# A change to a kernel

A Trainium2 kernel in raw Bass. Each change is traced through the code before it is run; then its result is given, and at the end why.

## The inputs

From the reference program:

~~~python
kernel_name = 'mk_gps_d1_gnn_r8_9b73bc'
~~~

The reference program's inputs, by name, type and shape:

~~~text
x: float32 [1250, 512]
src: int32 [21250]
dst: int32 [21250]
L0_gnn_gate_W: float32 [512, 4]
L0_gnn_gate_b: float32 [4]
L0_gnn_Wl: float32 [4, 2, 512, 512]
L0_gnn_bl: float32 [4, 2, 512]
L0_gnn_Wr: float32 [4, 2, 512, 512]
L0_mix_w_qkv: float32 [512, 1536]
L0_mix_w_out: float32 [512, 512]
L0_mix_b_out: float32 [512]
L0_ffn_gate_w: float32 [16, 512]
L0_ffn_expert_bias: float32 [16]
L0_ffn_shared_gate_up: float32 [1024, 512]
L0_ffn_shared_down: float32 [512, 512]
L0_ffn_expert_gate_up: float32 [16, 1024, 512]
L0_ffn_expert_down: float32 [16, 512, 512]
~~~

## The kernel

This version passes the check below. Parts that the changes do not touch are left out, as marked.

~~~python
import math
from contextlib import ExitStack
import concourse.bass as bass
from concourse import mybir
from concourse.alu_op_type import AluOpType as ALU
F32, F32R, BF16 = mybir.dt.float32, mybir.dt.float32r, mybir.dt.bfloat16
I16, I32, U32 = mybir.dt.int16, mybir.dt.int32, mybir.dt.uint32
ACT = mybir.ActivationFunctionType
AX = mybir.AxisListType
P = 128
N, D, E = 1250, 512, 21250
NT = math.ceil(N / P)
NP = NT * P
LAST = N - (NT - 1) * P
KD = D // P
# ... lines 16 to 18 left out
ET = math.ceil(E / P)
EFULL = E // P
ETAIL = E - EFULL * P
WIN = 32
NW = NP // WIN
VISITS = 6
LONG = 3 * NW
ETP = ET + VISITS
KEY = NP + WIN
WC = NT * WIN
# ... lines 29 to 32 left out
O_AFTER = {5: 0, 6: 1, 7: 2, 9: 3, 10: 4, 11: 5}
DEN = 72
# ... lines 35 to 42 stand in the diff
HP = 4
VW = 130
NE, TOPK, FF = 16, 3, 512
GU = 2 * FF
ROUTED = (TOPK * N + NE * P) // P
TILES = NT + ROUTED
ROW = 528
# ... lines 50 to 56 stand in the diff
LIVE_OF, LIVE_N = NE + 1, 2 * NE + 1
def program(nc, x, src, dst, gate_w, gate_b, wl, bl, wr, w_qkv, w_out, b_out, ffn_gate, ffn_bias,
# ... lines 59 to 61 left out
    def at(name, shape, dtype, offset):
# ... lines 63 to 65 left out
    def here(name, shape, dtype):
        n = size[dtype]
        for s in shape[1:]:
            n *= s
        t = at(name, shape, dtype, place[0])
        place[0] += (n + 31) // 32 * 32
        assert base + place[0] <= nc.sbuf_usable_end, (name, place[0])
        return t
    ident = here("ident", [P, P], F32)
    valid = here("valid", [P, NT], F32)
    coef = here("coef", [P, NT, GE], F32)
    inv_nat = here("inv_nat", [P, NT], F32)
    stats = here("stats", [P, NT, 6], F32)
# ... lines 79 to 85 stand in the diff
    pref4 = here("pref4", [P, NT, GE], F32)
    fill = here("fill", [P, ROW], F32)
    place[0] = X0 = (place[0] + 255) // 256 * 256
# ... lines 89 to 95 stand in the diff
    V0 = place[0]
    V = here("V", [P, NT, HP, VW], F32)
    QT = here("QT", [P, KD, NP], F32)
    W0 = place[0]
    WQKV = here("WQKV", [P, KD, 3 * D], F32)
    WO = [at(f"WO{s}", [P, KD, D], t, W0 + m * KD * D * 4)
# ... lines 102 to 131 left out
    ok = here("ok", [NW, 3, ET], F32)
    it_t = here("it_t", [NW, 2, ET], F32)
    lohi = here("lohi", [NW, 5], F32)
    row_f = here("row_f", [1, 3 * NW], F32)
    row_d = here("row_d", [1, NW], F32)
    place[0] = X0
# ... lines 138 to 143 stand in the diff
    AT0 = X0 + NT * D * 4 * 2 + KD * NP * 4
    place[0] = AT0
    hs = [[here(f"hs{s}{i}", [P, KD, P], F32R) for s in ("XH", "XL", "AH", "AL")] for i in range(2)]
    agt = [here(f"agt{s}", [P, KD, P], F32R) for s in "HL"]
# ... lines 148 to 150 left out
    XN_H = at("XN_H", [P, NT, D], F32R, R0)
# ... lines 152 to 171 left out
    aconv_low = here("aconv_low", [P, NT, P], F32R)
    aconv = [here(f"aconv{i}", [P, NT, P], F32R) for i in range(2)]
    upper4 = here("upper4", [P, P], F32)
    ones4 = here("ones4", [P, P], F32)
    cnt4 = here("cnt4", [P, 6, GE], F32)
# ... lines 177 to 183 stand in the diff
    ht = [here(f"ht{s}", [P, KD, P], F32R) for s in "HL"]
    GUW = [here(f"GUW{s}", [P, 2, KD, GU], F32R) for s in "HL"]
    DNW = [here(f"DNW{s}", [P, 2, KD, D], F32R) for s in "HL"]
    raw = here("raw", [P, WB, D], F32)
# ... lines 188 to 199 left out
    XR = here("XR", [P, NT, ROW], F32)
# ... lines 201 to 223 left out
    which = here("which", [P, 2, NE, NE], F32)
    upper = here("upper", [P, P], F32)
    ones2 = here("ones2", [P, P], F32)
    B = [ctx.enter_context(nc.psum_tensor(f"B{i}", [P, 512], F32)) for i in range(8)]
    counts = nc.dram_tensor("counts", [ROWS, AROW], F32, kind="Internal").ap()
    hidden = nc.dram_tensor("hidden", [ROWS, D], F32, kind="Internal").ap()
    chosen_ids = nc.dram_tensor("chosen_ids", [(GTILES + 2) * P, 16], U32, kind="Internal").ap()
    slots = nc.dram_tensor("slots", [(TILES + 1) * P, ROW], F32, kind="Internal").ap()
    def sem(name):
        return ctx.enter_context(nc.semaphore(name))
    ready = {n: sem(n) for n in (
# ... lines 235 to 238 left out
        "at_pe", "den_pe", "den_done", "at_factor", "at_whole", "at_h", "at_done", "wo_h", "wo_l", "o_pe", "o_done", "mix_setup",
# ... lines 240 to 248 stand in the diff
        "prep_pe", "prep_h", "prep_l", "xg_in", "xt_tpe", "xt_h", "xt_l", "gate_pe", "up_pe",
        "sig_done", "hid_done", "h_tpe", "ht_h", "ht_l", "dn_pe", "y_done", "y_added", "y_free", "meta_done",
        "t_chain", "xg_read", "waited",
    )}
    x_in = [sem(f"x_in{i}") for i in range(NT // X_TILES + 1)]
    t_out = [sem(f"t_out{i}") for i in range(2)]
    raw_in = [sem(f"raw_in{i}") for i in range(WB // RB)]
    S = ready
    block = ctx.enter_context(nc.Block())
    def cols(n):
        return slice(n * P, (n + 1) * P)
    def wait_first(eng, name, value):
        eng.wait_ge(S[name], value)
        eng.sem_inc(S["waited"], 1)
# ... lines 263 to 269 left out
    def tile_counter(eng, name):
        count = eng.alloc_register(name)
        eng.reg_mov(count, 0)
        return count
    def tiles_before(eng, count, e):
        return eng.snap(count, min_val=e, max_val=GTILES - GE + e)
    def chosen_tiles(eng, count, e, n, tile, between=lambda: None):
        tile(tiles_before(eng, count, e), True)
        eng.reg_add(count, count, 1)
        between()
        with eng.If(n > 1):
# ... lines 281 to 288 stand in the diff
    def bank4(b):
        return B[b][:, :].rearrange("p (k n) -> p k n", k=KD)
    def live_experts(eng):
        return eng.value_load(nt_i[0:1, LIVE_N:LIVE_N + 1], min_val=TOPK, max_val=NE)
# ... lines 293 to 310 left out
    def _(sp):
# ... lines 312 to 315 left out
        sp.dma_start(X[0:LAST, NT - 1, :], x[(NT - 1) * P:N, :]).then_inc(x_in[-1], 16)
# ... lines 317 to 322 left out
                         t[EFULL * P:E].rearrange("(t p) -> t p", t=1)).then_inc(S["edge_in"], 16)
# ... lines 324 to 330 stand in the diff
            n = min(per, TILES + 1 - t)
# ... lines 332 to 336 left out
        def first_weights(e):
            for k, t in ((0, wr), (KD, wl)):
                sp.dma_start(W1R[:, k:k + KD, :], t[e, 0].rearrange("(k p) n -> p k n", p=P)).then_inc(S["w1_in"], 16)
        def second_weights(e):
            for k, t in ((0, wr), (KD, wl)):
# ... lines 342 to 348 stand in the diff
        sp.dma_start(out[(NT - 1) * P:N, :], X[0:LAST, NT - 1, :]).then_inc(S["x_out"], 16)
        sp.wait_ge(S["gm_made"], 1)
        row_bias(b1, 0, 0, "b1_in")
        row_bias(b2, 0, 1, "b2_in")
        sp.dma_start(chosen_ids.rearrange("(t p) c -> p t c", p=P), padid[:, :].unsqueeze(1).to_broadcast([P, GTILES + 2, 16]))\
# ... lines 354 to 360 stand in the diff
            for i in range(NT):
                sp.wait_ge(S["t_done"], e * NT + i + 1)
                if i == 0 and e > 0:
                    s, _ = tiles_of(sp, e)
                    wait_first(sp, "ow_in", s * 16)
                sp.dma_start(hidden[i * P:(i + 1) * P, :], tr[i % 2][:, :]).then_inc(t_out[i % 2], 16)
# ... lines 367 to 381 left out
        wait_first(sp, "ar_in", tiles_of(sp, GE - 1)[0] * 16 + 48)
        for r in range(WB // RB):
            w = sh_gu[r * RB * P:(r + 1) * RB * P, :] if r < 2 else sh_dn
            sp.dma_start(raw[:, r * RB:(r + 1) * RB, :], w.rearrange("(q p) d -> p q d", p=P)).then_inc(raw_in[r], 16)
        made = tiles_made(sp)
# ... lines 387 to 393 stand in the diff
        wait_first(sp, "y2_added", early * 16 + 16)
        for t0 in range(0, NT - 1, X_TILES):
            if t0 == X_TILES:
                wait_first(sp, "y2_added", made * 16 + 16)
            sp.dma_start(X[:, t0:t0 + X_TILES, :],
                         out[t0 * P:(t0 + X_TILES) * P, :].rearrange("(t p) d -> p t d", p=P)).then_inc(x_in[t0 // X_TILES], 16)
        sp.wait_ge(S["x_zero"], 2)
        sp.dma_start(X[0:LAST, NT - 1, :], out[(NT - 1) * P:N, :]).then_inc(x_in[-1], 16)
# ... lines 402 to 408 left out
        def next_rows():
# ... lines 410 to 412 left out
            sp.dma_start(xg[:, :], slots[bass.ds(g * P + P, P), :]).then_inc(S["xg_in"], 16)
# ... lines 414 to 422 left out
        for r in range(WB // RB):
            sp.wait_ge(S["prep_pe"], WB + (r + 1) * RB)
            raw_blocks(chosen, r)
        live_n = live_experts(sp)
        with sp.Fori(1, live_n - 1) as e:
# ... lines 428 to 430 left out
            for r in range(WB // RB):
                sp.wait_ge(S["prep_pe"], e * WB + (WB + (r + 1) * RB))
# ... lines 433 to 441 left out
    def _(pool):
        done = [0]
        def link(ins):
            done[0] += 1
            ins.then_inc(S["pool_chain"], 1)
            pool.wait_ge(S["pool_chain"], done[0])
# ... lines 448 to 454 left out
        link(pool.affine_select(out=ident[:, :], in_=ident[:, :], compare_op=ALU.not_equal, fill=1.0,
                                base=0, pattern=[[-1, P]], channel_multiplier=1))
        link(pool.memset(valid[:, :], 1.0))
        link(pool.affine_select(out=valid[:, :], in_=valid[:, :], compare_op=ALU.is_ge, fill=0.0,
                                base=N - 1, pattern=[[-P, NT]], channel_multiplier=-1))
# ... lines 460 to 488 left out
        link(pool.affine_select(out=heads[:, :, :, :], in_=heads[:, :, :, :], compare_op=ALU.is_ge, fill=0.0,
                                base=0, pattern=[[32 * P // 2, 3], [P, HP], [1, P]], channel_multiplier=-P // 2))
        link(pool.affine_select(out=heads[:, :, :, :], in_=heads[:, :, :, :], compare_op=ALU.is_ge, fill=0.0,
                                base=P // 2 - 1, pattern=[[-32 * P // 2, 3], [-P, HP], [-1, P]],
                                channel_multiplier=P // 2))
        pool.sem_inc(S["mix_setup"], 1)
        pool.wait_ge(S["o_pe"], NT)
        pool.wait_ge(S["at_ready"], 1)
# ... lines 497 to 500 left out
        link(pool.memset(upper4[:, :], 1.0))
# ... lines 502 to 508 stand in the diff
            for k in range(GSEL):
                pool.indirect_dma_start(
                    out=chosen_ids, out_offset=bass.IndirectOffsetOnAxis(ap=sl4_u[0:r, k, i:i + 1], axis=0),
# ... lines 512 to 516 left out
        def take(which, g):
            pool.tensor_copy(idx[which][:, :], gs[:, bass.ds(g, 1), 0]).then_inc(S["g_idx"], 1)
        def row_counts():
            pool.indirect_dma_start(
                out=arow[:, :], out_offset=None, in_=counts,
                in_offset=bass.IndirectOffsetOnAxis(ap=idx[0][:, 0:1], axis=0)).then_inc(S["ar_in"], 16)
        pool.wait_ge(S["gs_in"], 16)
        pool.wait_ge(S["x_out"], 32)
# ... lines 525 to 537 left out
        def own_rows(g, taken, stored=None):
            wait_first(pool, "owt_pe", g + 1)
            take(1, g)
            if stored is not None:
                for t in t_out:
                    pool.wait_ge(t, stored)
            wait_first(pool, "g_idx", taken)
            pool.indirect_dma_start(
# ... lines 546 to 557 stand in the diff
        row_counts()
        count = tile_counter(pool, "pool_chosen")
        for e in range(GE):
            _, n = tiles_of(pool, e)
            g = tiles_before(pool, count, e)
# ... lines 563 to 591 left out
        link(pool.affine_select(out=upper[:, :], in_=upper[:, :], compare_op=ALU.is_gt, fill=0.0,
                                base=0, pattern=[[1, P]], channel_multiplier=-1))
# ... lines 594 to 637 left out
        add_rows(pool.snap(tile_no, min_val=NT + TOPK, max_val=TILES))
    @block.scalar
    def _(act):
# ... lines 641 to 643 left out
        for i in range(NT):
            act.wait_ge(S["xt_pe"], i + 1)
            act.activation(XT[:, :, cols(i)], B[i % 2][:, :].rearrange("p (k n) -> p k n", k=KD),
                           ACT.Copy).then_inc(S["xt_done"], 1)
# ... lines 648 to 654 stand in the diff
            act.wait_ge(S["ft_relu"], n + 1)
# ... lines 656 to 666 left out
        for i in range(NT):
# ... lines 668 to 676 left out
            act.activation(V[:, i, :, 0:P], B[4 + i % 2][:, :].rearrange("p (h m) -> p h m", h=HP),
                           ACT.Copy).then_inc(S["v_done"], 1)
            window_pair(PAIR_AFTER_V[i])
        def at_high(n):
            (c, w), h = CHUNKS[n // HP], n % HP
            act.wait_ge(S["at_whole"], n + 1)
            act.activation(QH[:, h, c:c + w], expo[n % 3][:, 0:w], ACT.Copy).then_inc(S["at_h"], 1)
        act.wait_ge(S["wqkv_in"], 32)
        act.activation(WO[1][:, :, :], WO[0][:, :, :], ACT.Copy).then_inc(S["wo_h"], 1)
        window_pair(PAIR_AFTER_DEN)
        act.wait_ge(S["kv_pe"], HP)
        for n in range(NT):
            act.activation(XN_H[:, n, :], XN[:, n, :], ACT.Copy).then_inc(S["xn_h"], 1)
        for n in range(12):
# ... lines 691 to 694 left out
            act.activation(expo[n % 3][:, 0:w], B[2 + n % 2][:, 0:w], ACT.Copy).then_inc(S["at_factor"], 1)
# ... lines 696 to 698 left out
        def w1_high(e, k):
            act.wait_ge(S["w1_in"], e * 32 + 32)
            act.activation(W1[0][:, k, :], W1R[:, k, :], ACT.Copy).then_inc(S["w1_h"], 1)
        def w2_high(e, k):
            act.wait_ge(S["w2_in"], e * 32 + 32)
            act.activation(W2[0][:, k, :], W2R[:, k, :], ACT.Copy).then_inc(S["w2_h"], 1)
        def rows_high(u):
            if u >= 2:
                act.wait_ge(S["l1_pe"], u - 1)
            i = u % NT
# ... lines 709 to 732 stand in the diff
                act.wait_ge(S["ar_made"], NT)
# ... lines 734 to 737 left out
            if i >= 2:
# ... lines 739 to 779 stand in the diff
            act.activation(dest, bank4(PREP_BANKS[q % PRING]), ACT.Copy).then_inc(S["prep_h"], 1)
# ... lines 781 to 786 left out
        def logits_out(i):
            act.wait_ge(S["f_lg"], i + 1)
            act.activation(lgT[:, cols(i)], B[5][0:NE, 0:P], ACT.Copy).then_inc(S["f_lgdone"], 1)
        for i in range(NT):
# ... lines 791 to 795 left out
            act.activation(xft[i % 2][:, :, :], bank4(i % 2), ACT.Copy).then_inc(S["xt_done"], 1)
# ... lines 797 to 800 left out
        act.activation(xt[0][:, :, :], bank4(2), ACT.Copy).then_inc(S["xt_h"], 1)
# ... lines 802 to 804 left out
        def xt_high(n):
            act.wait_ge(S["xt_tpe"], n)
            act.activation(xt[0][:, :, :], bank4(2), ACT.Copy).then_inc(S["xt_h"], 1)
# ... lines 808 to 810 left out
        def rows(g):
# ... lines 812 to 814 left out
            act.activation(y[:, :], B[5][:, :], ACT.Copy, scale=y_gate[:, 0:1]).then_inc(S["y_done"], 1)
        def tile(e, first, shared_next=None):
            g = act.snap(tile_no, min_val=0, max_val=TILES - 1)
            par = (e + 1) & 1 if first else None
            def blocks(*qs):
                for q in qs if first else ():
                    wait_first(act, "prep_pe", e * WB + (WB + q + 1))
# ... lines 822 to 825 left out
                    act.activation(dest.rearrange("p o k n -> p (o k) n"), bank4(PREP_BANKS[q % PRING]),
                                   ACT.Copy).then_inc(S["prep_h"], 1)
# ... lines 828 to 834 left out
            act.activation(ht[0][:, :, :], bank4(2), ACT.Copy).then_inc(S["ht_h"], 1)
            act.reg_add(tile_no, tile_no, 1)
        experts(act, tile)
        rows(act.snap(tile_no, min_val=NT + TOPK, max_val=TILES))
    @block.vector
    def _(dve):
        done = [0]
        def link(ins):
            done[0] += 1
            ins.then_inc(S["chain"], 1)
            dve.wait_ge(S["chain"], done[0])
        def normalise_groups():
# ... lines 847 to 858 left out
            def rows(c):
# ... lines 860 to 935 left out
        def one_hots(slot, v, tile_col, window):
            dve.tensor_scalar(low1[:, slot, v, :], iota_low[:, :], lowT[:, tile_col], None, ALU.is_equal)
            return dve.tensor_scalar(key1[:, slot, v, :], iota_key[:, :], keyT[:, tile_col],
                                     neg_win[:, window], ALU.subtract, ALU.is_equal)
        def hot_pair(p):
            for w in (2 * p, 2 * p + 1):
# ... lines 942 to 944 left out
                for v in range(VISITS):
                    one_hots(w % 2, v, bass.ds(lo + v, 1), slice(w, w + 1)).then_inc(S["hot_ready"], 1)
# ... lines 947 to 1012 left out
        long = dve.value_load(bounds_i[0:1, LONG:LONG + 1], min_val=0, max_val=ETP)
        def windows_done():
            dve.wait_ge(S["win_done"], NW)
# ... lines 1016 to 1034 stand in the diff
            link(dve.memset(pref4[:, 0, :], 0.0))
            for i in range(1, NT):
# ... lines 1037 to 1039 left out
        def residual(i):
# ... lines 1041 to 1045 left out
            dve.tensor_tensor(X[:, i, :], X[:, i, :], B[4 + i % 2][:, :], ALU.add).then_inc(S["o_done"], 1)
# ... lines 1047 to 1065 left out
                gating[i]()
        def low_counts(i):
# ... lines 1068 to 1074 stand in the diff
        def w1_low(e, k):
            dve.wait_ge(S["w1_h"], e * K2 + k + 1)
            rest(W1[1][:, k, :], W1R[:, k, :], W1[0][:, k, :]).then_inc(S["w1_l"], 1)
        def w2_low(e, k):
            dve.wait_ge(S["w2_h"], e * K2 + k + 1)
            rest(W2[1][:, k, :], W2R[:, k, :], W2[0][:, k, :]).then_inc(S["w2_l"], 1)
        def rows_low(u):
# ... lines 1082 to 1084 left out
            rest(hs[i % 2][3][:, :, :], AXT[:, :, cols(i)], hs[i % 2][2][:, :, :]).then_inc(S["hs_l"], 1)
        def rows_out(i):
            dve.wait_ge(S["ag_tpe"], i + 1)
            dve.tensor_copy(AXT[:, :, cols(i)], bank4(i % 2)).then_inc(S["ag_done"], 1)
        def chosen_slots():
# ... lines 1090 to 1106 left out
            for k in range(GSEL):
                link(dve.tensor_tensor(tmp4[:, :, :], rank4[:, :, :], pick4[:, k, :, :], ALU.mult))
                link(dve.tensor_reduce(sl4[:, k, :], tmp4[:, :, :], AX.X, ALU.add))
# ... lines 1110 to 1128 stand in the diff
            dve.tensor_copy(rows[:, INV:INV + 1], inv_nat[:, i:i + 1])
            link(dve.tensor_copy(rows[:, COEF:COEF + GE], coef[:, i, :]))
            dve.sem_inc(S["ar_made"], 1)
# ... lines 1132 to 1141 left out
        dve.sem_inc(S["ep_read"], 1)
# ... lines 1143 to 1162 stand in the diff
            dve.wait_ge(S["b2_in"], 16 * (e + 1))
# ... lines 1164 to 1166 left out
        count = tile_counter(dve, "dve_chosen")
        for e in range(GE):
# ... lines 1169 to 1174 stand in the diff
                if u >= 2:
                    dve.wait_ge(t_out[i % 2], 16 * ((NT + u) // 2))
# ... lines 1177 to 1180 left out
                dve.wait_ge(S["gh_done"], u + 1)
# ... lines 1182 to 1195 stand in the diff
                dve.wait_ge(S["g_chain"], g * 2 + 2)
# ... lines 1197 to 1206 stand in the diff
            def next_weights():
# ... lines 1208 to 1214 stand in the diff
        for q in range(WB):
            dve.wait_ge(S["prep_h"], q + 1)
            pair = [w[:, 0, :, cols(q)] for w in GUW] if q < GU // P else [w[:, 0, :, cols(q - GU // P)] for w in DNW]
            low_part(pair[1], pair[0], bank4(PREP_BANKS[q % PRING]), "prep_l")
# ... lines 1219 to 1222 left out
        def gates(n, c, shared=None):
            def row(c0, c1):
# ... lines 1225 to 1249 left out
        def tile(e, first, shared_next=None):
# ... lines 1251 to 1253 left out
            def blocks(*qs):
                for q in qs if first else ():
                    dve.wait_ge(S["prep_h"], e * WB + (WB + q + 1))
# ... lines 1257 to 1314 left out
        def place():
            dve.wait_ge(S["f_rank"], 1)
            counts = B[3][:, NT * NE:(NT + 1) * NE]
# ... lines 1318 to 1349 left out
        gates(dve.snap(routed, min_val=TOPK + 1, max_val=ROUTED + 1), g * STEPS + STEPS - 1)
    @block.tensor
    def _(pe):
        def product(bank, pairs, start=True, stop=True):
# ... lines 1354 to 1445 left out
        def output_rows(i):
# ... lines 1447 to 1449 left out
            if i >= 2:
                pe.wait_ge(S["o_done"], i - 1)
# ... lines 1452 to 1465 left out
        long = pe.value_load(bounds_i[0:1, LONG:LONG + 1], min_val=0, max_val=ETP)
        with pe.If(long > 0):
            more = pe.alloc_register("pe_more")
            pe.reg_mov(more, 1)
            with pe.Fori(0, NW) as w:
                at = pe.value_load(bounds_i[0:1, bass.ds(w + NW, 1)], min_val=VISITS, max_val=ETP - 1)
                end = pe.value_load(bounds_i[0:1, bass.ds(w + 2 * NW, 1)], min_val=VISITS, max_val=ETP - 1)
                with pe.If(end > at):
                    with pe.Fori(at, end):
                        pe.wait_ge(S["lhot_ready"], pe.snap(more, min_val=1, max_val=NW * ET))
                        pe.matmul(B[6][:, 0:WC], low1[:, 0, 0, :], key1[:, 0, 0, :], start=True, stop=True)\
                            .then_inc(S["long_pe"], 1)
# ... lines 1478 to 1501 stand in the diff
                for m, part in enumerate((high, low)):
                    last = pe.matmul(bank, counts[:, a, :], part[:, a, :], start=not begun and a == 0 and m == 0,
                                     stop=stop and a == NT - 1 and m == 1, skip_group_check=True)
            return last
        def low_summed(bank, counts, high):
            for a in range(NT):
                last = pe.matmul(bank, counts[:, a, :], high[:, a, :], start=False, stop=False, skip_group_check=True)
            return last
        def transpose_rows_out(i):
# ... lines 1511 to 1513 left out
            for k in range(KD):
                last = pe.transpose(B[i % 2][:, cols(k)], tr[i % 2][:, cols(k)], ident[:, :])
            last.then_inc(S["ag_tpe"], 1)
# ... lines 1517 to 1526 stand in the diff
                pe.wait_ge(S["o_done"], NT - 1)
# ... lines 1528 to 1543 stand in the diff
                pe.wait_ge(S["gm_made"], 1)
# ... lines 1545 to 1550 left out
        def first_layer(e, i):
# ... lines 1552 to 1557 left out
            rows = hs[i % 2]
            for k in range(K2):
                if i == 0:
                    pe.wait_ge(S["w1_l"], e * K2 + k + 1)
# ... lines 1562 to 1571 left out
        def summed_product(g, e):
            pe.wait_ge(S["w2_l"], e * K2 + K2)
            pe.wait_ge(S["ep_read"], g + 1)
            pe.wait_ge(S["agt_l"], g + 1)
            second_layer(agt, KD, False)
        def own_product(g):
            pe.wait_ge(S["owt_l"], g + 2)
            second_layer(owt, 0, True).then_inc(S["pr_pe"], 1)
        def own_transposed(g):
            pe.wait_ge(S["ow_in"], g * 16 + 16)
# ... lines 1582 to 1607 stand in the diff
                    pe.wait_ge(S["t_done"], e * NT + NT - 1)
                def rows_there(a):
                    if first:
                        pe.wait_ge(S["gl_done"], e * NT + a + 1)
# ... lines 1612 to 1635 stand in the diff
            last.then_inc(S["prep_pe"], 1)
# ... lines 1637 to 1644 left out
        def shared_block(q):
            if q % RB == 0:
                pe.wait_ge(raw_in[q // RB], 16)
# ... lines 1648 to 1658 stand in the diff
            last = pe.transpose(B[2][:, k * NE:(k + 1) * NE], fg_raw[:, cols(k)], ident[0:NE, 0:NE])
# ... lines 1660 to 1668 left out
        def transpose_rows(n, shared=None):
            if shared is None:
                pe.wait_ge(S["xg_in"], n * 16)
            for k in range(KD):
                rows = xg[:, cols(k)] if shared is None else XR[:, shared, cols(k)]
# ... lines 1674 to 1698 left out
        def tile(e, first, shared_next=None):
            g = pe.snap(tile_no, min_val=0, max_val=TILES - 1)
            par = e & 1
            def blocks(r):
                for q in range(r * RB, (r + 1) * RB) if first else ():
                    if q % RB == 0:
                        pe.wait_ge(raw_in[r], e * 16 + 32)
                    pe.wait_ge(S["prep_l"], e * WB + (WB + q - PRING + 1))
# ... lines 1707 to 1724 left out
        pe.wait_ge(S["prep_l"], WB)
# ... lines 1726 to 1734 left out
        down(pe.snap(tile_no, min_val=NT + TOPK, max_val=TILES))
# ... lines 1736 to 1753 left out
~~~

## The check

Each version is built for the chip and then run in the instruction-level simulator with its race detector on. The run must end, and the outputs must be finite and agree with the reference within bounds. A version can fail by a data race, a semaphore race, a deadlock, NaN or inf, wrong values, a read of memory that it has not written, or a refusal by the build. The simulator fills memory that was never written with NaN and refuses most reads of bytes that still belong to an earlier tile.

## Change 1, to the kernel above

~~~diff
--- before.py
+++ after.py
@@ -35,8 +35,9 @@
 GE = 4
 GSEL = 2
 GTILES = (GSEL * N + GE * P) // P
-AROW = NP + 16
-INV, COEF = NP, NP + 1
+HALF = NP // 2
+AROW = HALF + 16
+INV, COEF = HALF, HALF + 1
 ROWS = N + P
 K2 = 2 * KD
 W2_AFTER = {4: (0,), 5: (1,), 6: (2, 3), 7: (4, 5), 8: (6, 7)}
@@ -50,7 +51,7 @@
 GCOL, SCOL, TCOL = D, D + 4, D + 8
 WB = GU // P + D // P
 RB = 4
-PREP_BANKS = (3, 4, 6, 7)
+PREP_BANKS = (6, 7, 3, 4)
 PRING = len(PREP_BANKS)
 SHARED_APART = 3
 DUMP = N
@@ -79,7 +80,6 @@
     mv = here("mv", [P, NT, 2], F32)
     rstd = here("rstd", [P, 4, NT], F32)
     bounds_i = here("bounds_i", [1, 3 * NW + 1], I32)
-    ident_r = here("ident_r", [P, P], F32R)
     gn_i = here("gn_i", [P, 2 * GE + 1], I32)
     pick4 = here("pick4", [P, 2, NT, GE], F32)
     M4 = here("M4", [P, NT + 1, GE], F32)
@@ -89,7 +89,7 @@
     X = here("X", [P, NT, D], F32)
     XN = here("XN", [P, NT, D], F32)
     XT = here("XT", [P, KD, NP], F32)
-    AT = here("AT", [P, NT, NP], I16)
+    AT = here("AT", [P, NT, NT, P], I16)
     R0 = place[0]
     XN_L = at("XN_L", [P, NT, D], F32R, X0 + NT * D * 4)
     K = here("K", [P, NT, D], F32)
@@ -138,6 +138,7 @@
     conv = here("conv", [P, NT, P], F32R)
     conv_low = here("conv_low", [P, NT, P], F32R)
     arow = here("arow", [P, AROW], F32)
+    cols16 = here("cols16", [P, NT, P], I16)
     agr = here("agr", [P, D], F32)
     own = here("own", [P, D], F32)
     assert place[0] <= X0 + NT * D * 4
@@ -177,7 +178,7 @@
     cnt4_i = here("cnt4_i", [P, GE], I32)
     rank4 = here("rank4", [P, NT, GE], F32)
     tmp4 = here("tmp4", [P, NT, GE], F32)
-    astage = [here(f"astage{i}", [P, AROW], F32) for i in range(2)]
+    rows16 = [here(f"rows16{i}", [P, AROW], F32) for i in range(2)]
     assert place[0] <= W20 + 2 * K2 * D * 4
     place[0] = X0 + NT * D * 4
     xt = [here(f"xt{s}", [P, KD, P], F32R) for s in "HL"]
@@ -240,9 +241,9 @@
         "hot_ready", "lhot_ready", "long_pe", "long_done", "at_ready", "win_pe", "win_done",
         "bias_added", "xn_h", "xn_l", "conv_done", "conv_l", "ag_low_pe", "ag_pe", "ag_inv", "ag_scaled", "ag_tpe", "ag_done",
         "gm_made", "gm_sel", "gm_rank", "gm_slots", "gs_fill", "gs_put", "gs_in",
-        "ar_pe", "ar_h", "ar_d", "ar_made", "x_out", "w1_in", "w2_in", "w1_h", "w1_l", "w2_h", "w2_l", "b1_in", "b2_in",
+        "rt_in", "ar_made", "x_out", "w1_in", "w2_in", "w1_h", "w1_l", "w2_h", "w2_l", "b1_in", "b2_in",
         "hs_h", "hs_l", "l1_pe", "t_done", "gh_done", "gl_done",
-        "ar_in", "ow_in", "cv_pe", "cv_h", "cv_d", "cv_l", "ag2_pe", "ag2_s", "agt_pe", "agt_h", "agt_l",
+        "ar_in", "ow_in", "cv_in", "cv_d", "cv_l", "ag2_pe", "ag2_s", "agt_pe", "agt_h", "agt_l",
         "owt_pe", "owt_h", "owt_l", "pr_pe", "ep_read", "ep_done", "meta_ok", "g_chain", "g_idx", "y2_added",
         "f_lg", "f_lgdone", "f_lgt", "f_aff", "f_sel", "f_rank", "f_slots", "f_ranked",
         "fill_made", "f_consts", "f_filled", "f_small", "f_placed", "fgt_pe", "fgt_done",
@@ -281,8 +282,8 @@
             with eng.Fori(1, n):
                 tile(eng.snap(count, min_val=e + 1, max_val=GTILES - GE + e), False)
                 eng.reg_add(count, count, 1)
-    def counts_banks():
-        return [(B[5][:, :], 0, 4), (B[6][:, :], 4, 4), (B[7][:, 0:2 * P], 8, 2)]
+    def counts_of(row):
+        return row[:, 0:HALF].bitcast(I16)
     def routed_tile(eng, count):
         eng.reg_add(count, count, 1)
         return eng.snap(count, min_val=1, max_val=ROUTED + 1)
@@ -324,7 +325,7 @@
         sp.dma_start(WQKV[:, :, :], w_qkv.rearrange("(k p) n -> p k n", p=P)).then_inc(S["wqkv_in"], 16)
         sp.wait_ge(S["fill_made"], 1)
         sp.dma_start(out[DUMP:DUMP + P, :], fill[:, 0:D]).then_inc(S["f_filled"], 16)
-        for r0, c0, c1, t in [(NP, 0, D, counts), (NP, D, 2 * D, counts), (NP, 2 * D, AROW, counts), (NP, 0, D, hidden)]:
+        for r0, c0, c1, t in [(NP, 0, D, counts), (NP, D, AROW, counts), (NP, 0, D, hidden)]:
             sp.dma_start(t[r0:ROWS, c0:c1], fill[0:ROWS - NP, 0:c1 - c0]).then_inc(S["gs_fill"], 16)
         per = 8
         for t in range(NT, TILES + 1, per):
@@ -342,7 +343,13 @@
                 sp.dma_start(W2R[:, k:k + KD, :], t[e, 1].rearrange("(k p) n -> p k n", p=P)).then_inc(S["w2_in"], 16)
         def row_bias(dest, e, m, name):
             sp.dma_start(dest[:, :], bl[e, m, :].partition_broadcast(P)).then_inc(S[name], 16)
+        def counts_rows(i):
+            sp.dma_start_transpose(counts_of(rows16[i % 2]).rearrange("p (a n) -> p a n", n=P),
+                                   AT[:, i, :, :].rearrange("p a n -> p (a n)")).then_inc(S["rt_in"], 16)
         sp.wait_ge(S["o_pe"], NT)
+        sp.wait_ge(S["at_ready"], 1)
+        counts_rows(0)
+        counts_rows(1)
         first_weights(0)
         sp.wait_ge(S["o_done"], NT)
         sp.dma_start(out[0:(NT - 1) * P, :].rearrange("(t p) d -> p t d", p=P), X[:, 0:NT - 1, :]).then_inc(S["x_out"], 16)
@@ -354,7 +361,10 @@
             .then_inc(S["gs_fill"], 16)
         for i in range(NT):
             sp.wait_ge(S["ar_made"], i + 1)
-            sp.dma_start(counts[i * P:(i + 1) * P, :], astage[i % 2][:, :]).then_inc(t_out[i % 2], 16)
+            sp.dma_start(counts[i * P:(i + 1) * P, :], rows16[i % 2][:, :]).then_inc(t_out[i % 2], 16)
+            if 1 <= i < NT - 1:
+                sp.wait_ge(t_out[(i + 1) % 2], 16 * ((i + 1) // 2))
+                counts_rows(i + 1)
         sp.wait_ge(S["gs_put"], 16 * NT * GSEL)
         sp.dma_start(gs[:, :, :], chosen_ids.rearrange("(t p) c -> p t c", p=P)).then_inc(S["gs_in"], 16)
         for e in range(GE):
@@ -387,7 +397,7 @@
         wait_first(sp, "pr_pe", made)
         sp.dma_start(fg_raw[:, :], ffn_gate).then_inc(S["f_small"], 16)
         sp.dma_start(fb[:, :], ffn_bias.partition_broadcast(P)).then_inc(S["f_small"], 16)
-        for name in ("cv_h", "cv_d", "meta_ok"):
+        for name in ("cv_d", "meta_ok"):
             sp.wait_ge(S[name], made + 1)
         wait_first(sp, "ar_in", made * 16 + 32)
         early = sp.value_load(gn_i[0:1, 2 * GE:2 * GE + 1], min_val=GE, max_val=GTILES)
@@ -502,7 +512,7 @@
         link(pool.affine_select(out=upper4[:, :], in_=upper4[:, :], compare_op=ALU.is_gt, fill=0.0,
                                 base=0, pattern=[[1, P]], channel_multiplier=-1))
         pool.sem_inc(S["gm_made"], 1)
-        pool.wait_ge(S["gs_fill"], 16 * 5)
+        pool.wait_ge(S["gs_fill"], 16 * 4)
         pool.wait_ge(S["gm_slots"], 1)
         for i in range(NT):
             r = P if i < NT - 1 else LAST
@@ -546,12 +556,12 @@
                 out=own[:, :], out_offset=None, in_=hidden,
                 in_offset=bass.IndirectOffsetOnAxis(ap=idx[1][:, 0:1], axis=0)).then_inc(S["ow_in"], 16)
         def next_counts(g, taken):
-            pool.wait_ge(S["cv_pe"], g + 2)
+            pool.wait_ge(S["cv_d"], g + 2)
             wait_first(pool, "meta_ok", g + 2)
             take(0, g + 2)
             wait_first(pool, "g_idx", taken)
             row_counts()
-        pool.wait_ge(S["cv_pe"], 1)
+        pool.wait_ge(S["cv_d"], 1)
         pool.wait_ge(S["meta_ok"], 1)
         take(0, 1)
         pool.wait_ge(S["g_idx"], 2)
@@ -648,7 +658,7 @@
         def window_pair(p):
             for w in (2 * p, 2 * p + 1):
                 act.wait_ge(S["win_pe"], w + 1)
-                act.activation(AT[:, :, w * WIN:(w + 1) * WIN],
+                act.activation(AT[:, w // (P // WIN), :, w % (P // WIN) * WIN:(w % (P // WIN) + 1) * WIN],
                                B[6 + w % 2][:, 0:WC].rearrange("p (a w) -> p a w", a=NT), ACT.Copy).then_inc(S["win_done"], 1)
         def below(dest, bank, n, done_sem):
             act.activation(dest, bank, ACT.Relu, scale=-1.0).then_inc(S["ft_relu"], 1)
@@ -709,24 +719,17 @@
             act.wait_ge(S["ag_done"], i + 1)
             act.activation(hs[i % 2][0][:, :, :], XT[:, :, cols(i)], ACT.Copy)
             act.activation(hs[i % 2][2][:, :, :], AXT[:, :, cols(i)], ACT.Copy).then_inc(S["hs_h"], 1)
-        def counts_high(g):
-            act.wait_ge(S["cv_pe"], g + 1)
-            for bank, a, n in counts_banks()[0:2]:
-                last = act.activation(conv[:, a:a + n, :], bank.rearrange("p (a n) -> p a n", n=P), ACT.Copy)
-            last.then_inc(S["cv_h"], 1)
+        def counts_columns(g):
+            wait_first(act, "ar_in", g * 16 + 16)
+            if not (isinstance(g, int) and g == 0):
+                act.wait_ge(S["cv_d"], g)
+            act.dma_start_transpose(cols16[:, :, :], counts_of(arow)).then_inc(S["cv_in"], 16)
         act.wait_ge(S["at_ready"], 1)
-        act.activation(ident_r[:, :], ident[:, :], ACT.Copy)
         for i in range(2):
             if i == 1:
                 act.wait_ge(S["at_done"], 12)
-            act.activation(aconv[i][:, :, :], AT[:, :, cols(i)], ACT.Copy).then_inc(S["conv_done"], 1)
+            act.activation(aconv[i][:, :, :], AT[:, i, :, :], ACT.Copy).then_inc(S["conv_done"], 1)
         for i in range(NT):
-            act.wait_ge(S["ar_pe"], i + 1)
-            if i >= 2:
-                act.wait_ge(t_out[i % 2], 16 * (i // 2))
-            for bank, a, n in counts_banks()[0:2]:
-                last = act.activation(astage[i % 2][:, a * P:(a + n) * P], bank, ACT.Copy)
-            last.then_inc(S["ar_h"], 1)
             if i >= 2:
                 w1_high(0, i - 2)
             if i == NT - 1:
@@ -739,41 +742,41 @@
                 act.wait_ge(S["ag_tpe"], i - 1)
             act.activation(tr[i % 2][:, :], B[3 + i % 2][:, :], ACT.Copy, scale=inv_nat[:, i:i + 1]).then_inc(S["ag_scaled"], 1)
             if i + 2 < NT:
-                act.activation(aconv[i % 2][:, :, :], AT[:, :, cols(i + 2)], ACT.Copy).then_inc(S["conv_done"], 1)
+                act.activation(aconv[i % 2][:, :, :], AT[:, i + 2, :, :], ACT.Copy).then_inc(S["conv_done"], 1)
         act.sem_inc(S["ag2_s"], 1)
         act.wait_ge(S["gm_slots"], 1)
-        def own_high(g):
+        def rows_back(g):
             act.wait_ge(S["owt_pe"], g + 2)
             act.activation(owt[0][:, :, :], bank4(4), ACT.Relu).then_inc(S["owt_h"], 1)
+            act.wait_ge(S["agt_pe"], g + 1)
+            act.activation(agt[0][:, :, :], bank4(3), ACT.Copy).then_inc(S["agt_h"], 1)
         def chosen_tile(g, first):
+            if not first:
+                rows_back(g - 1)
+            counts_columns(g + 1)
             act.wait_ge(S["ag2_pe"], g + 1)
             act.wait_ge(S["meta_ok"], g + 1)
             act.activation(agr[:, :], B[2][:, :], ACT.Copy, scale=metas[0][:, 0:1]).then_inc(S["ag2_s"], 1)
-            counts_high(g + 1)
-            if not first:
-                own_high(g - 1)
-            act.wait_ge(S["agt_pe"], g + 1)
-            act.activation(agt[0][:, :, :], bank4(3), ACT.Copy).then_inc(S["agt_h"], 1)
         count = tile_counter(act, "act_chosen")
         for e in range(GE):
             for i in range(NT):
                 u = e * NT + i
+                if e > 0 and i == 0:
+                    rows_back(tiles_before(act, count, e) - 1)
                 if u + 2 < GE * NT:
                     rows_high(u + 2)
                 act.wait_ge(S["t_done"], u + 1)
                 act.activation(GH[:, i, :], tr[i % 2][:, :], ACT.Relu).then_inc(S["gh_done"], 1)
-                if e > 0 and i == 0:
-                    own_high(tiles_before(act, count, e) - 1)
                 for k in W2_AFTER.get(i, ()):
                     w2_high(e, k)
                 if i == NT - 3 and e == 0:
-                    counts_high(0)
+                    counts_columns(0)
             _, n = tiles_of(act, e)
             def next_weights():
                 for k in range(K2 if e + 1 < GE else 0):
                     w1_high(e + 1, k)
             chosen_tiles(act, count, e, n, chosen_tile, next_weights)
-        own_high(tiles_before(act, count, GE) - 1)
+        rows_back(tiles_before(act, count, GE) - 1)
         for q in range(WB):
             act.wait_ge(S["prep_pe"], q + 1)
             dest = GUW[0][:, 0, :, cols(q)] if q < GU // P else DNW[0][:, 0, :, cols(q - GU // P)]
@@ -1016,19 +1019,21 @@
             with dve.If(long > 0):
                 more = dve.alloc_register("dve_more")
                 dve.reg_mov(more, 1)
-                with dve.Fori(0, NW) as w:
-                    at = dve.value_load(bounds_i[0:1, bass.ds(w + NW, 1)], min_val=VISITS, max_val=ETP - 1)
-                    end = dve.value_load(bounds_i[0:1, bass.ds(w + 2 * NW, 1)], min_val=VISITS, max_val=ETP - 1)
-                    with dve.If(end > at):
-                        with dve.Fori(at, end) as t:
-                            m = dve.snap(more, min_val=1, max_val=NW * ET)
-                            one_hots(0, 0, bass.ds(t, 1), bass.ds(w, 1)).then_inc(S["lhot_ready"], 1)
-                            dve.wait_ge(S["long_pe"], m)
-                            part = AT[:, :, bass.ds(w * WIN, WIN)]
-                            dve.tensor_tensor(part, part, B[6][:, 0:WC].rearrange("p (a w) -> p a w", a=NT), ALU.add)\
-                                .then_inc(S["long_done"], 1)
-                            dve.wait_ge(S["long_done"], m)
-                            dve.reg_add(more, more, 1)
+                with dve.Fori(0, NT) as i:
+                    for q in range(P // WIN):
+                        w = i * (P // WIN) + q
+                        at = dve.value_load(bounds_i[0:1, bass.ds(w + NW, 1)], min_val=VISITS, max_val=ETP - 1)
+                        end = dve.value_load(bounds_i[0:1, bass.ds(w + 2 * NW, 1)], min_val=VISITS, max_val=ETP - 1)
+                        with dve.If(end > at):
+                            with dve.Fori(at, end) as t:
+                                m = dve.snap(more, min_val=1, max_val=NW * ET)
+                                one_hots(0, 0, bass.ds(t, 1), bass.ds(w, 1)).then_inc(S["lhot_ready"], 1)
+                                dve.wait_ge(S["long_pe"], m)
+                                part = AT[:, bass.ds(i, 1), :, q * WIN:(q + 1) * WIN].rearrange("p o a w -> p (o a) w")
+                                dve.tensor_tensor(part, part, B[6][:, 0:WC].rearrange("p (a w) -> p a w", a=NT), ALU.add)\
+                                    .then_inc(S["long_done"], 1)
+                                dve.wait_ge(S["long_done"], m)
+                                dve.reg_add(more, more, 1)
             dve.sem_inc(S["at_ready"], 1)
         def expert_ranks():
             link(dve.tensor_tensor(M4[:, 0:NT, :], M4[:, 0:NT, :], valid[:, :].unsqueeze(2).to_broadcast([P, NT, GE]), ALU.mult))
@@ -1068,7 +1073,7 @@
             with dve.If(long > 0):
                 dve.wait_ge(S["conv_done"], i + 1)
                 dve.wait_ge(S["ag_low_pe"], i + 1)
-                dve.tensor_tensor(aconv_low[:, :, :], AT[:, :, cols(i)], aconv[i % 2][:, :, :].bitcast(F32), ALU.subtract)\
+                dve.tensor_tensor(aconv_low[:, :, :], AT[:, i, :, :], aconv[i % 2][:, :, :].bitcast(F32), ALU.subtract)\
                     .then_inc(S["conv_l"], 1)
         def rest(dest, source, high):
             return dve.tensor_tensor(dest, source, high.bitcast(F32), ALU.subtract)
@@ -1110,19 +1115,13 @@
             link(dve.tensor_copy(sl4_u[:, :, :], sl4[:, :, :]))
             dve.sem_inc(S["gm_slots"], 1)
         dve.wait_ge(S["o_pe"], NT)
-        for t in astage:
+        for t in rows16:
             link(dve.memset(t[:, INV:AROW], 0.0))
         for i in range(NT):
-            rows = astage[i % 2]
+            rows = rows16[i % 2]
             low_counts(i)
-            dve.wait_ge(S["ar_pe"], i + 1)
-            if i >= 2:
-                dve.wait_ge(t_out[i % 2], 16 * (i // 2))
-            for bank, a, n in counts_banks()[2:3]:
-                dve.tensor_copy(rows[:, a * P:(a + n) * P], bank).then_inc(S["ar_d"], 1)
-            dve.wait_ge(S["ar_d"], i + 1)
-            dve.wait_ge(S["ar_h"], i + 1)
-            link(dve.tensor_reduce(inv_nat[:, i:i + 1], rows[:, 0:NP], AX.X, ALU.add))
+            dve.wait_ge(S["rt_in"], (i + 1) * 16)
+            link(dve.tensor_reduce(inv_nat[:, i:i + 1], counts_of(rows), AX.X, ALU.add))
             link(dve.tensor_scalar(inv_nat[:, i:i + 1], inv_nat[:, i:i + 1], 1.0, None, ALU.max))
             link(dve.reciprocal(inv_nat[:, i:i + 1], inv_nat[:, i:i + 1]))
             dve.sem_inc(S["ag_inv"], 1)
@@ -1143,20 +1142,22 @@
         dve.wait_ge(S["ar_in"], 16)
         dve.tensor_copy(metas[0][:, :], arow[:, INV:AROW]).then_inc(S["meta_ok"], 1)
         link(dve.memset(metas[1][:, :], 0.0))
-        def counts_rest(g):
-            dve.wait_ge(S["cv_pe"], g + 1)
-            for bank, a, n in counts_banks()[2:3]:
-                dve.tensor_copy(conv[:, a:a + n, :], bank.rearrange("p (a n) -> p a n", n=P)).then_inc(S["cv_d"], 1)
+        def counts_taken(g):
+            dve.wait_ge(S["cv_in"], g * 16 + 16)
+            if not (isinstance(g, int) and g == 0):
+                dve.wait_ge(S["ag2_pe"], g)
             with dve.If(long > 0):
-                dve.wait_ge(S["cv_h"], g + 1)
-                dve.wait_ge(S["cv_d"], g + 1)
-                for bank, a, n in counts_banks():
-                    last = rest(conv_low[:, a:a + n, :], bank.rearrange("p (a n) -> p a n", n=P), conv[:, a:a + n, :])
-                last.then_inc(S["cv_l"], 1)
-        def own_low(g):
+                dve.tensor_copy(conv[:, :, :], cols16[:, :, :]).then_inc(S["cv_l"], 1)
+                dve.wait_ge(S["cv_l"], g * 2 + 1)
+                rest(conv_low[:, :, :], cols16[:, :, :], conv[:, :, :]).then_inc(S["cv_l"], 1)
+                dve.wait_ge(S["cv_l"], g * 2 + 2)
+            dve.tensor_copy(conv[:, :, :], cols16[:, :, :]).then_inc(S["cv_d"], 1)
+        def rows_rest(g):
             dve.wait_ge(S["owt_h"], g + 1)
             dve.scalar_tensor_tensor(owt[1][:, :, :], bank4(4), 0.0, owt[0][:, :, :].bitcast(F32),
                                      op0=ALU.max, op1=ALU.subtract).then_inc(S["owt_l"], 1)
+            dve.wait_ge(S["agt_h"], g + 1)
+            rest(agt[1][:, :, :], bank4(3), agt[0][:, :, :]).then_inc(S["agt_l"], 1)
         def epilogue(g, e, meta_at):
             dve.wait_ge(S["pr_pe"], g + 1)
             dve.wait_ge(S["y2_added"], g * 16 + 16)
@@ -1169,6 +1170,8 @@
             _, n = tiles_of(dve, e)
             for i in range(NT):
                 u = e * NT + i
+                if e > 0 and i == 0:
+                    rows_rest(tiles_before(dve, count, e) - 1)
                 dve.wait_ge(S["l1_pe"], u + 1)
                 if i == 0:
                     dve.wait_ge(S["b1_in"], 16 * (e + 1))
@@ -1182,14 +1185,14 @@
                 dve.scalar_tensor_tensor(GL[:, i, :], tr[i % 2][:, :], 0.0, GH[:, i, :].bitcast(F32),
                                          op0=ALU.max, op1=ALU.subtract).then_inc(S["gl_done"], 1)
                 if e > 0 and i == 0:
-                    own_low(tiles_before(dve, count, e) - 1)
                     epilogue(tiles_before(dve, count, e) - 1, e - 1, 1)
                 for k in W2_AFTER.get(i, ()):
                     w2_low(e, k)
                 if i == NT - 3 and e == 0:
-                    counts_rest(0)
+                    counts_taken(0)
             def chosen_tile(g, first):
-                counts_rest(g + 1)
+                if not first:
+                    rows_rest(g - 1)
                 dve.tensor_copy(metas[2][:, :], metas[1][:, :]).then_inc(S["g_chain"], 1)
                 dve.wait_ge(S["g_chain"], g * 2 + 1)
                 dve.tensor_copy(metas[1][:, :], metas[0][:, :]).then_inc(S["g_chain"], 1)
@@ -1197,10 +1200,7 @@
                 dve.wait_ge(S["ag2_s"], g + 2)
                 dve.wait_ge(S["ar_in"], g * 16 + 32)
                 dve.tensor_copy(metas[0][:, :], arow[:, INV:AROW]).then_inc(S["meta_ok"], 1)
-                if not first:
-                    own_low(g - 1)
-                dve.wait_ge(S["agt_h"], g + 1)
-                rest(agt[1][:, :, :], bank4(3), agt[0][:, :, :]).then_inc(S["agt_l"], 1)
+                counts_taken(g + 1)
                 if not first:
                     epilogue(g - 1, e, 2)
                     dve.wait_ge(S["ep_done"], g)
@@ -1208,7 +1208,7 @@
                 for k in range(K2 if e + 1 < GE else 0):
                     w1_low(e + 1, k)
             chosen_tiles(dve, count, e, n, chosen_tile, next_weights)
-        own_low(tiles_before(dve, count, GE) - 1)
+        rows_rest(tiles_before(dve, count, GE) - 1)
         epilogue(tiles_before(dve, count, GE) - 1, GE - 1, 1)
         def low_part(dest_l, dest_h, bank, done_sem):
             return dve.tensor_tensor(dest_l, bank, dest_h.bitcast(F32), ALU.subtract).then_inc(S[done_sem], 1)
@@ -1478,24 +1478,6 @@
                         pe.reg_add(more, more, 1)
         for i in range(O_AFTER[11] + 1, NT):
             output_rows(i)
-        def count_rows(i):
-            def one(counts, a, stop):
-                bank, a0, _ = next(b for b in counts_banks() if b[1] <= a < b[1] + b[2])
-                return pe.matmul(bank[:, cols(a - a0)], counts[:, a, :], ident_r[:, :],
-                                 start=counts is not aconv_low and a == a0, stop=stop, skip_group_check=True)
-            pe.wait_ge(S["conv_done"], i + 1)
-            if i >= 1:
-                pe.wait_ge(S["ar_h"], i)
-                pe.wait_ge(S["ar_d"], i)
-            for a in range(NT - 1):
-                one(aconv[i % 2], a, False)
-            with pe.If(long > 0):
-                pe.wait_ge(S["conv_l"], i + 1)
-                for a in range(NT):
-                    last = one(aconv_low, a, False)
-                if i == 0:
-                    last.then_inc(S["ag_low_pe"], 1)
-            one(aconv[i % 2], NT - 1, True).then_inc(S["ar_pe"], 1)
         def summed(bank, counts, high, low, begun=False, between=lambda a: None, stop=True, parts=range(NT)):
             for a in parts:
                 between(a)
@@ -1517,10 +1499,7 @@
         pe.wait_ge(S["xn_l"], NT)
         pe.sem_inc(S["ag_low_pe"], 1)
         for i in range(NT):
-            if i == 0:
-                pe.wait_ge(S["conv_done"], 1)
-            else:
-                count_rows(i)
+            pe.wait_ge(S["conv_done"], i + 1)
             if i >= 2:
                 pe.wait_ge(S["ag_scaled"], i - 1)
             if i == 1:
@@ -1528,16 +1507,10 @@
             bank = B[3 + i % 2][:, :]
             summed(bank, aconv[i % 2], XN_H, XN_L, parts=range(NT - 1))
             with pe.If(long > 0):
-                if i == 0:
-                    pe.wait_ge(S["conv_l"], 1)
-                    low_summed(bank, aconv_low, XN_H)
-                else:
-                    low_summed(bank, aconv_low, XN_H).then_inc(S["ag_low_pe"], 1)
+                pe.wait_ge(S["conv_l"], i + 1)
+                low_summed(bank, aconv_low, XN_H).then_inc(S["ag_low_pe"], 1)
             summed(bank, aconv[i % 2], XN_H, XN_L, begun=True, parts=(NT - 1,)).then_inc(S["ag_pe"], 1)
-            if i == 0:
-                pe.wait_ge(S["o_done"], NT)
-                count_rows(0)
-            else:
+            if i >= 1:
                 transpose_rows_out(i - 1)
             if i == 2:
                 pe.wait_ge(S["gm_sel"], 1)
@@ -1582,26 +1555,26 @@
             for k in range(KD):
                 last = pe.transpose(B[4][:, cols(k)], own[:, cols(k)], ident[:, :])
             last.then_inc(S["owt_pe"], 1)
-        def counts_back(g):
-            pe.wait_ge(S["ar_in"], g * 16 + 16)
-            for a in range(NT):
-                bank, a0, _ = next(b for b in counts_banks() if b[1] <= a < b[1] + b[2])
-                last = pe.transpose(bank[:, cols(a - a0)], arow[:, cols(a)], ident[:, :])
-            last.then_inc(S["cv_pe"], 1)
+        def sum_transposed(g):
+            pe.wait_ge(S["ag2_s"], g + 2)
+            for k in range(KD):
+                last = pe.transpose(B[3][:, cols(k)], agr[:, cols(k)], ident[:, :])
+            last.then_inc(S["agt_pe"], 1)
         count = tile_counter(pe, "pe_chosen")
         for e in range(GE):
             _, n = tiles_of(pe, e)
             for i in range(NT):
+                if i == 0 and e > 0:
+                    own_transposed(tiles_before(pe, count, e) - 1)
+                    sum_transposed(tiles_before(pe, count, e) - 1)
                 first_layer(e, i)
                 if i == 0 and e > 0:
-                    own_transposed(tiles_before(pe, count, e) - 1)
                     summed_product(tiles_before(pe, count, e) - 1, e - 1)
                     own_product(tiles_before(pe, count, e) - 1)
-                if i == NT - 3 and e == 0:
-                    pe.wait_ge(S["ar_made"], NT)
-                    counts_back(0)
             def chosen_tile(g, first):
-                pe.wait_ge(S["cv_h"], g + 1)
+                if not first:
+                    own_transposed(g - 1)
+                    sum_transposed(g - 1)
                 pe.wait_ge(S["cv_d"], g + 1)
                 pe.wait_ge(S["ag2_s"], g + 1)
                 if first:
@@ -1612,24 +1585,15 @@
                 summed(B[2][:, :], conv, GH, GL, between=rows_there, parts=range(NT - 1))
                 with pe.If(long > 0):
                     pe.wait_ge(S["gl_done"], e * NT + NT)
-                    pe.wait_ge(S["cv_l"], g + 1)
                     low_summed(B[2][:, :], conv_low, GH)
                 summed(B[2][:, :], conv, GH, GL, begun=True, between=rows_there, parts=(NT - 1,)).then_inc(S["ag2_pe"], 1)
-                counts_back(g + 1)
                 if not first:
-                    own_transposed(g - 1)
                     summed_product(g - 1, e)
-                pe.wait_ge(S["ag2_s"], g + 2)
-                for k in range(KD):
-                    last = pe.transpose(B[3][:, cols(k)], agr[:, cols(k)], ident[:, :])
-                last.then_inc(S["agt_pe"], 1)
-                if not first:
                     own_product(g - 1)
             chosen_tiles(pe, count, e, n, chosen_tile)
         last_tile = tiles_before(pe, count, GE) - 1
         own_transposed(last_tile)
-        summed_product(last_tile, GE - 1)
-        own_product(last_tile)
+        sum_transposed(last_tile)
         def weight_block(q):
             for k in range(KD):
                 last = pe.transpose(B[PREP_BANKS[q % PRING]][:, cols(k)], raw[:, q, cols(k)], ident[:, :])
@@ -1648,11 +1612,11 @@
             if q >= PRING:
                 pe.wait_ge(S["prep_l"], q - PRING + 1)
             weight_block(q)
-        wait_first(pe, "cv_h", last_tile + 2)
-        wait_first(pe, "cv_d", last_tile + 2)
-        with pe.If(long > 0):
-            wait_first(pe, "cv_l", last_tile + 2)
-        for q in range(WB):
+        for q in range(2):
+            shared_block(q)
+        summed_product(last_tile, GE - 1)
+        own_product(last_tile)
+        for q in range(2, WB):
             shared_block(q)
         pe.wait_ge(S["f_small"], 32)
         for k in range(KD):
~~~

### Trace

1. Hunks in order.
- Constants: HALF=640, AROW=656, INV=640, COEF=641. PREP_BANKS becomes (6,7,3,4).
- `ident_r` goes. AT becomes [P,NT,NT,P] I16. `cols16` is added; `astage` becomes `rows16`.
- Semaphores: rt_in and cv_in are added; ar_pe, ar_h, ar_d, cv_pe and cv_h go.
- `counts_of` views 640 fp32 as 1280 int16. The counts fill is two column pieces.
- SP: `counts_rows` transposes AT[:, i] into rows16[i%2], two before the loop and one per trip after. The later SP wait drops cv_h.
- Pool: gs_fill 64; cv_d replaces cv_pe.
- ACT: new AT index; `counts_columns` transposes arow into cols16; `rows_back`.
- DVE: long loop split into i and q; rt_in wait; `counts_taken`; `rows_rest`.
- PE: `count_rows` and `counts_back` go; own/sum transposes move ahead; two shared blocks precede the last second-layer product.

2. Layout. The window copy writes `AT[:, w // 4, :, w % 4 * 32 ...]`. w=0 goes to block 0, columns 0..31; w=5 to block 1, columns 32..63; w=39 to block 9, columns 96..127. So AT[low,i,a,n] counts edges from source a*128+low to destination i*128+n. `counts_rows` should give out[n,a,low]=AT[low,i,a,n], a row of counts per destination. `counts_columns` gives cols16[low,a,n]=arow[n,a*128+low], which is what `conv[:, a, :]` feeds as the stationary operand. The long path uses w=i*4+q in the same order as PE's flat loop. Values are consistent.

3. Sizes. arow shrinks from 5184 to 2624 bytes, 2560 less; cols16 takes 10*128*2=2560. The sum below X is unchanged. rows16 shrinks. Fill pieces are 512 and 144 wide, both within ROW=528. gs_fill gets 3+1 DMAs, 64. These close.

4. Legality. The Trainium skill's DMA page requires a 2-byte type, SBUF destination, partition count a multiple of 16, 32-byte alignment and an SP or ACT queue for a transpose. int16 is 2 bytes though the page names bf16 and fp16; 128 partitions, buffers rounded to 32 bytes, SP and ACT: nothing printed breaks it. The reduce writes fp32 from int16. No refusal is shown.

5. Do SP's and ACT's transposes overlap? That would corrupt both. ACT waits `ar_in` 16; Pool's first gather follows `gs_in`, and SP issues that load after ar_made reached all ten. ar_made 10 follows rt_in 160, so all SP transposes have landed. Closed.

6. AT is overlaid by hs at AT0. ACT writes hs in `rows_high`. At i==NT-1 ACT waits `ar_made, NT`, and DVE reaches that only after rt_in 160. AT is read out by then, provided the first `rows_high` stands after that wait, which lies in omitted lines.

7. rows16 reuse. SP trip 1 waits t_out[0]≥16 (store 0) before counts_rows(2); trip 4 waits t_out[1]≥32 (stores 1 and 3) before counts_rows(5); trip 8 waits t_out[1]≥64 (stores 1,3,5,7) before counts_rows(9). DVE's writes of INV and COEF follow rt_in of that same transpose, so they follow the store too. Closed.

8. rt_in arithmetic. SP runs `counts_rows(0)` then `counts_rows(1)` with no wait between, each `.then_inc(S["rt_in"], 16)`. DVE at i=0 runs `dve.wait_ge(S["rt_in"], (i + 1) * 16)`, value 16, then reduces rows16[0]. Can the 16 be made of increments from both? The Trainium skill's DMA page says a DMA posts its 16 as separate steps, from up to 16 engines that finish independently, and that with two DMAs in flight on one semaphore a wait for the first's total can pass on the second's early increments; being on the same queue does not order completions. Here 9 from the first and 7 from the second satisfy it while part of rows16[0] is unwritten. Does another wait order them? Before the reduce DVE has the o_pe wait, the linked memsets and `low_counts(0)`, which touches conv_done and ag_low_pe, none of them tied to a transpose. SP stores rows16[0] only after ar_made 1, which depends on the same weak wait. Nothing closes it.

9. Does it persist? At i=1 the wait is 32, the sum of both, with no third issued: counts_rows(2) follows ar_made 2. From then each transpose is issued after DVE has seen all earlier ones. So the fault is the first wait alone. Elsewhere this kernel keeps partial waits apart: x_in, t_out and raw_in are lists with a semaphore per overlapping slot, while f_small is waited at its total of 32.

10. cv_in. ACT issues counts_columns(g+1) after cv_d g+1, and DVE increments cv_d g+1 after cv_in g*16+16. One transpose is in flight at a time. arow is overwritten by `next_counts(g)` only after cv_d g+2 and meta_ok g+2, both after its readers. cols16 is guarded by the same cv_d wait.

11. conv. `counts_taken(g)` waits ag2_pe g before overwriting; in the long case the first copy, the subtraction and the second copy are separated by cv_l 2g+1 and 2g+2. PE then waits cv_d g+1, which follows them all. Closed.

12. Cycles. ACT tile g needs ar_in g*16+32, from the gather that waits cv_d g+1, done in tile g-1. PE own_transposed(g-1) needs ow_in g*16; the gather waits owt_pe g, from tile g-1. sum_transposed(g-1) needs ag2_s g+1, from ACT's previous tile. The printed waits have no cycle; Pool's exact loop order is omitted.

13. Banks at the end. Shared blocks 0 and 1 use B6 and B7, free of the counts now. Blocks 2 and 3 use B3 and B4 after PE passed agt_l and owt_l in the last products. GUW low parts, which overlay agt, are written by DVE after epilogue's pr_pe. GUW high ends at X0+57344, below agt at X0+77824. Closed on the printed addresses.

14. Long path in aggregation: ag_low_pe starts at 1 and rises after each `low_summed`; low_counts(i) waits i+1. Consistent.

15. Weighing: the one open fault is DVE's wait for rt_in 16 with 32 outstanding. It stands on every input and is in the program regardless of timing, so a race detector on semaphores should name it at the first transposes. The remaining doubt is whether the simulator treats two transposes of one queue as ordered. The forecast is a semaphore race on rt_in.

Verdict before the run: it fails with a semaphore race (chance of passing: 25 in 100).

### Result

The version failed with a semaphore race.

~~~text
SemaphoreRace: DVE (I-6940) waits for semaphore $168 rt_in >= 16, which can be met by SP (I-244) (incremented it to 16) and also by SP (I-245) (incremented it to 32): on hardware the wait may pass after either.
~~~

## Trying a fix

Step 8 found this fault. SP I-244 and I-245 are `counts_rows(0)` and `counts_rows(1)`, taking `rt_in` to 16 and 32; DVE I-6940 is the wait for 16 at i=0. A semaphore per `rows16` slot separates them and keeps both transposes in flight.

~~~diff
--- before.py
+++ after.py
@@ -242,5 +242,5 @@
         "bias_added", "xn_h", "xn_l", "conv_done", "conv_l", "ag_low_pe", "ag_pe", "ag_inv", "ag_scaled", "ag_tpe", "ag_done",
         "gm_made", "gm_sel", "gm_rank", "gm_slots", "gs_fill", "gs_put", "gs_in",
-        "rt_in", "ar_made", "x_out", "w1_in", "w2_in", "w1_h", "w1_l", "w2_h", "w2_l", "b1_in", "b2_in",
+        "ar_made", "x_out", "w1_in", "w2_in", "w1_h", "w1_l", "w2_h", "w2_l", "b1_in", "b2_in",
         "hs_h", "hs_l", "l1_pe", "t_done", "gh_done", "gl_done",
         "ar_in", "ow_in", "cv_in", "cv_d", "cv_l", "ag2_pe", "ag2_s", "agt_pe", "agt_h", "agt_l",
@@ -254,4 +254,5 @@
     x_in = [sem(f"x_in{i}") for i in range(NT // X_TILES + 1)]
     t_out = [sem(f"t_out{i}") for i in range(2)]
+    rt_in = [sem(f"rt_in{i}") for i in range(2)]
     raw_in = [sem(f"raw_in{i}") for i in range(WB // RB)]
     S = ready
@@ -346,5 +347,5 @@
         def counts_rows(i):
             sp.dma_start_transpose(counts_of(rows16[i % 2]).rearrange("p (a n) -> p a n", n=P),
-                                   AT[:, i, :, :].rearrange("p a n -> p (a n)")).then_inc(S["rt_in"], 16)
+                                   AT[:, i, :, :].rearrange("p a n -> p (a n)")).then_inc(rt_in[i % 2], 16)
         sp.wait_ge(S["o_pe"], NT)
         sp.wait_ge(S["at_ready"], 1)
@@ -1121,5 +1122,5 @@
             rows = rows16[i % 2]
             low_counts(i)
-            dve.wait_ge(S["rt_in"], (i + 1) * 16)
+            dve.wait_ge(rt_in[i % 2], (i // 2 + 1) * 16)
             link(dve.tensor_reduce(inv_nat[:, i:i + 1], counts_of(rows), AX.X, ALU.add))
             link(dve.tensor_scalar(inv_nat[:, i:i + 1], inv_nat[:, i:i + 1], 1.0, None, ALU.max))
~~~

Each slot's semaphore has one transpose in flight: `counts_rows(i + 2)` follows `ar_made` i+1, which follows DVE's wait for transpose i. The counts are 16 to 80 on each of the two, and one more semaphore is allocated. The remaining risk is a fault that the first one hid, likely in overlaid memory: `rows16` is now written without the old wait for `o_done`, and the last shared blocks were moved. The repair itself looks sound. Chance of passing: 72 in 100.

The patched version passed the check.

The pass shows that no other race, deadlock or wrong value was behind the first fault on the paths that this simulator run took; the patched version was not run on a chip. The patch cures the fault and gives up only one more semaphore: the first two transposes stay in flight together. The forecast's "the last shared blocks were moved" is inexact: blocks 0 and 1, the first two, moved ahead of the last product. Its doubt about overlaid memory was a guess at left-out lines.

## Why change 1 failed

The Trainium skill's DMA page gives the rule: an increment of 16 is posted in parts, so two DMAs in flight on one semaphore can fill the first one's count, and a shared queue gives no completion order. On a chip DVE could reduce a partly written row into `inv_nat`. The earlier kernel filled the rows from PSUM, behind `ar_h` and `ar_d`.

The trace in hindsight. Step 8 decided it, and step 9 rightly confined the fault to the first wait.

Step 13 gives a false number: "GUW high ends at X0+57344". The two xt and two ht buffers start at X0+20480 and take 2048 bytes each, so GUW high runs from X0+28672 to X0+61440. That is still below agt at X0+77824, so its conclusion stands. Step 3 says "The sum below X is unchanged", but the buffers it sums start at X0 and share X's bytes, while below X the loss of `ident_r` frees 512 bytes; the fit holds all the same. Step 1's "one per trip after" is loose: trips 0 and 9 issue no transpose.

The first result settles step 15's doubt: the checker does not take two transposes of one SP queue as ordered for this wait. Step 6 rested on left-out lines for where the first `rows_high` stands, and step 12 on Pool's omitted loop. The patched version passed with both unchanged.

To carry over. When several DMAs increment one completion semaphore, list at every wait the increments that it does not count. Each must be ordered after the wait, or after the increments that it counts; one queue issuing them all does not give that order. Where neither holds, put the DMAs on separate semaphores, issue the later one after the wait, or wait for the total of all in flight.
